# A change to a kernel

A Trainium2 kernel in raw Bass. Each change is traced through the code before it is run; then its result is given, and at the end why.

## The inputs

From the reference program:

~~~python
kernel_name = 'mk_hybrid_d1_jaxref_r8_91c56b'
~~~

The reference program's inputs, by name, type and shape:

~~~text
L0_attn_a_x: float32 [16, 256, 128]
L0_attn_a_W_attn: float32 [128, 384]
L0_attn_a_W_proj: float32 [128, 128]
L0_attn_b_W_in: float32 [128, 512]
L0_attn_b_conv_w: float32 [4, 1, 256]
L0_attn_b_conv_b: float32 [256]
L0_attn_b_W_x: float32 [256, 96]
L0_attn_b_W_dt: float32 [64, 256]
L0_attn_b_b_dt: float32 [256]
L0_attn_b_A_log: float32 [256, 16]
L0_attn_b_D: float32 [256]
L0_attn_b_W_out: float32 [256, 128]
L0_ffn_w_freq_real: float32 [128, 128]
L0_ffn_w_freq_imag: float32 [128, 128]
L0_ffn_bias: float32 [128]
~~~

## The kernel

This version passes the check below.

~~~python
from contextlib import ExitStack
import numpy as np
import concourse.bass as bass
from concourse import mybir
F32 = mybir.dt.float32
BF16 = mybir.dt.bfloat16
ALU = mybir.AluOpType
ACT = mybir.ActivationFunctionType
AX = mybir.AxisListType
P = 128
B, T, C = 16, 256, 128
TT = T // P
NH, HS, NL = 16, 8, 64
NP = NH // 2
POOLED = T // NL
NITER = 6
ZC = NL + HS
VC = HS + 1
DI, DT = 256, 2
NS, RK, KC = 16, 64, 4
NQ = 4
NU = DT * NS // NQ
EPS = 1e-5
LN_MOST = 2.0 ** 62
TAB = {}
_at = 0
for _name, _n in (("ident", P), ("halfones", P), ("cos", P), ("sin", P), ("nsin", P), ("icos", P),
                  ("insin", P), ("headmask", 4), ("part1", 1), ("part2", 1), ("eps", 1), ("one", 1)):
    TAB[_name] = (_at, _at + _n)
    _at += _n
TABW = _at
def shape_tables():
    tab = np.zeros((P, TABW), np.float32)
    p = np.arange(P)
    angle = 2 * np.pi * (np.outer(p, p) % C) / C
    def put(name, a):
        tab[:, TAB[name][0]:TAB[name][1]] = a
    put("ident", np.eye(P))
    put("halfones", (p[:, None] // NL == p[None, :] // NL))
    put("cos", np.cos(angle))
    put("sin", np.sin(angle))
    put("nsin", -np.sin(angle))
    put("icos", np.cos(angle) / C)
    put("insin", -np.sin(angle) / C)
    put("headmask", (p[:, None] // HS % 4 == np.arange(4)[None, :]) / POOLED)
    put("part1", -(p[:, None] // NS >= 1).astype(np.float32))
    put("part2", -(p[:, None] // NS >= 2).astype(np.float32))
    put("eps", EPS)
    put("one", 1.0)
    pick = np.zeros((3 * NS, NS, P), np.float32)
    for r in range(3 * NS):
        pick[r, r % NS, :] = 1.0
    return tab, pick.reshape(3 * NS, NS * P)
class Link:
    def __init__(self, sem, per_batch):
        self.sem, self.per_batch = sem, per_batch
    def start(self, b):
        self.base, self.n = b * self.per_batch, 0
    def __call__(self, eng, ins):
        self.n += 1
        ins.then_inc(self.sem, 1)
        eng.wait_ge(self.sem, self.base + self.n)
def hybrid_layer_kernel(nc, x, W_attn, W_proj, W_in, conv_w, conv_b, W_x, W_dt, b_dt, A_log, D, W_out,
                        w_re, w_im, bias, tab, pick, out):
    ctx = ExitStack()
    with ctx:
        def sb(name, shape, dt=F32):
            return ctx.enter_context(nc.sbuf_tensor(name, shape, dt))
        def sem(name):
            return ctx.enter_context(nc.semaphore(name))
        tb = sb("tb", [P, TABW])
        pick_f = sb("pick_f", [3 * NS, NS * P])
        pick_s = sb("pick_s", [3 * NS, NS, P], BF16)
        wqkv = sb("wqkv", [P, 3 * C])
        wproj = sb("wproj", [P, C])
        win = sb("win", [P, 2 * DI])
        convw_b = sb("convw_b", [P, KC, DI])
        wconv = sb("wconv", [P, KC, DI])
        convb = sb("convb", [P, DT])
        nconvb = sb("nconvb", [P, DT])
        wx = sb("wx", [P, DT, RK + 2 * NS])
        wx3 = sb("wx3", [P, DT, 2, 3, NS])
        wdt = sb("wdt", [RK, DI])
        bdt = sb("bdt", [P, DT])
        negA = sb("negA", [P, DT, NS])
        dskip = sb("dskip", [P, DT])
        wout = sb("wout", [P, DT, C])
        wre = sb("wre", [P, P])
        wim = sb("wim", [P, P])
        fT = sb("fT", [P, 2, P])
        ffnM = sb("ffnM", [P, P])
        bias_b = sb("bias_b", [P, C])
        def const(name):
            return tb[:, TAB[name][0]:TAB[name][1]]
        ident = const("ident")
        xin = sb("xin", [P, TT, C])
        a_st = sb("a_st", [P, TT, 6])
        pause = sb("pause", [P, 1])
        a_mv = sb("a_mv", [P, TT, 2])
        a_rs = sb("a_rs", [P, 4, TT])
        a_xn = sb("a_xn", [P, TT, C])
        a_xT = sb("a_xT", [P, T])
        qkT = sb("qkT", [P, 2, T])
        v1 = sb("v1", [P, TT, NH, VC])
        lm = sb("lm", [P, 2, NL])
        qz = sb("qz", [P, 4, NL])
        kz = sb("kz", [P, 4, NL])
        klu = sb("klu", [P, NL])
        nmaxL = sb("nmaxL", [P, TT * NH])
        EL = sb("EL", [P, 4, TT, 4 * NL])
        ELT = sb("ELT", [P, TT, NP, P])
        nmaxN = sb("nmaxN", [P, NP])
        EN = sb("EN", [P, NP, T])
        ENT = sb("ENT", [P, TT, NP, P])
        nmaxK = sb("nmaxK", [P, NP])
        Ks = sb("Ks", [P, NP, NL])
        sumK = sb("sumK", [P, NP])
        rsumK = sb("rsumK", [P, NP])
        den = sb("den", [P, NP])
        rden = sb("rden", [P, NP])
        Kbd = sb("Kbd", [P, NP, P])
        rsumN = sb("rsumN", [P, NP])
        wv = sb("wv", [P, NP, HS])
        Yz = sb("Yz", [P, NP, ZC])
        Hz = sb("Hz", [P, NP, ZC])
        Mr = sb("Mr", [P, NP, ZC])
        Ybd = sb("Ybd", [P, NP, P])
        Abd = sb("Abd", [P, NP, P])
        zp = sb("zp", [P, NP, 2 * VC])
        rsumL = sb("rsumL", [P, TT * NH])
        yat = sb("yat", [P, TT, NH, HS])
        yT = sb("yT", [P, T])
        x1 = sb("x1", [P, TT, C])
        x1b = sb("x1b", [P, TT, C])
        x2 = sb("x2", [P, TT, C])
        m_st = sb("m_st", [P, TT, 6])
        m_mv = sb("m_mv", [P, TT, 2])
        m_rs = sb("m_rs", [P, 4, TT])
        m_xn = sb("m_xn", [P, TT, C])
        xpT = sb("xpT", [P, KC - 1 + T])
        f_xT = sb("f_xT", [P, T])
        gate = sb("gate", [P, 2, DT, T])
        u = sb("u", [P, DT, T])
        sres = sb("sres", [P, DT, T])
        dlr = sb("dlr", [RK, T])
        bc = sb("bc", [3 * NS, 2, T])
        bch = sb("bch", [3 * NS, 2, T], BF16)
        bcs = sb("bcs", [3 * NS, 2, T], BF16)
        spa = sb("spa", [P, DT, T])
        spp = sb("spp", [P, DT, T])
        delta = sb("delta", [P, DT, T])
        du = sb("du", [P, DT, T])
        c_sb = sb("c_sb", [P, NS, T])
        dA = sb("dA", [P, 2, NQ, T])
        dBu = sb("dBu", [P, 2, NQ, T])
        hst = sb("hst", [P, 2, NQ, T])
        hc = sb("hc", [P, 2, NQ, T])
        ym = sb("ym", [P, DT, T])
        x3 = sb("x3", [P, TT, C])
        x3b = sb("x3b", [P, TT, C])
        x4 = sb("x4", [P, TT, C])
        PA = ctx.enter_context(nc.psum_tensor("PA", [P, 4, 512], F32))
        PM = ctx.enter_context(nc.psum_tensor("PM", [P, 4, 512], F32))
        names = """weights_in tables_in x_in x_out
            pick_cast convw_ready nconvb_ready wx3_ready negA_ready zeros_ready fT_ps fT_sb ffnM_ps ffnM_sb
            a_var a_rs0 a_xn_ready a_xT_ps a_xT_ready qk_ps qk_ready v_ps v_ready lm_ready
            K_ps K_sub K_exp K_ready L_ps L_sub L_exp LT_ps LT_act LT_dve
            N_ps N_max N_exp NT_ps NT_act NT_dve Kbd_ready cy_ps nv_ps Y_ready w_ready z0_ps z_ready
            Ybd_ready sq_ps A_bd M_ready cube_ps YZ_ready zp_ready
            y_ps y_ready yT_ps yT_ready proj_ps x1_ready x1b_ready
            f1_var f1_rs0 f1_xn_ready f1_xT_ps f1_xT_ready f1_ps x2_ready
            m_var m_rs0 m_xn_ready m_xT_ps m_xT_ready in_ps gate_exp gate_cut gate_ready u_ready
            dbl_ps dlr_ready bc_hi bc_ready dt_ps abs_read sp_ready delta_ready du_ready
            b_ps c_ps c_ready dA_ready dBu_ready h_ready hc_ready y_acc ym_ready out_ps x3_ready x3b_ready
            f2_var f2_rs0 f2_xn_ready f2_xT_ps f2_xT_ready f2_ps x4_ready
            dve_a dve_m act_a act_m filled expA""".split()
        S = {n: sem(n) for n in names}
        NW = 15
        dve_a, dve_m = Link(S["dve_a"], 19), Link(S["dve_m"], 14)
        act_a, act_m = Link(S["act_a"], 2), Link(S["act_m"], 4)
        block = ctx.enter_context(nc.Block())
        @block.sync
        def _(sp):
            def load_x(b):
                sp.dma_start(xin[:, :, :], x[bass.ds(b, 1), :, :].rearrange("b (t p) c -> p (b t) c", p=P)
                             ).then_inc(S["x_in"], 16)
            def store(b):
                sp.wait_ge(S["x4_ready"], b + 1)
                sp.dma_start(out[bass.ds(b, 1), :, :].rearrange("b (t p) c -> p (b t) c", p=P), x4[:, :, :]
                             ).then_inc(S["x_out"], 16)
            sp.dma_start(tb[:, :], tab).then_inc(S["tables_in"], 16)
            load_x(0)
            sp.dma_start(pick_f[:, :], pick).then_inc(S["weights_in"], 16)
            sp.dma_start(wqkv[:, :], W_attn).then_inc(S["weights_in"], 16)
            sp.dma_start(wproj[:, :], W_proj).then_inc(S["weights_in"], 16)
            sp.dma_start(wre[:, :], w_re).then_inc(S["weights_in"], 16)
            sp.dma_start(wim[:, :], w_im).then_inc(S["weights_in"], 16)
            sp.dma_start(win[:, :], W_in).then_inc(S["weights_in"], 16)
            sp.dma_start(convw_b[:, :, :], conv_w.rearrange("k a d -> a k d").broadcast_to([P, KC, DI])
                         ).then_inc(S["weights_in"], 16)
            sp.dma_start(convb[:, :], conv_b.rearrange("(t p) -> p t", p=P),
                         allow_slow_non_contiguous=True).then_inc(S["weights_in"], 16)
            sp.dma_start(wx[:, :, :], W_x.rearrange("(t p) r -> p t r", p=P)).then_inc(S["weights_in"], 16)
            sp.dma_start(wdt[:, :], W_dt).then_inc(S["weights_in"], 16)
            sp.dma_start(bdt[:, :], b_dt.rearrange("(t p) -> p t", p=P),
                         allow_slow_non_contiguous=True).then_inc(S["weights_in"], 16)
            sp.dma_start(negA[:, :, :], A_log.rearrange("(t p) n -> p t n", p=P)).then_inc(S["weights_in"], 16)
            sp.dma_start(dskip[:, :], D.rearrange("(t p) -> p t", p=P),
                         allow_slow_non_contiguous=True).then_inc(S["weights_in"], 16)
            sp.dma_start(wout[:, :, :], W_out.rearrange("(t p) c -> p t c", p=P)).then_inc(S["weights_in"], 16)
            sp.dma_start(bias_b[:, :], bias.rearrange("(a c) -> a c", a=1).broadcast_to([P, C])
                         ).then_inc(S["weights_in"], 16)
            with sp.Fori(1, B) as i:
                sp.wait_ge(S["x1_ready"], i)
                load_x(i)
                store(i - 1)
            store(B - 1)
            sp.wait_ge(S["x_out"], 16 * B)
        @block.tensor
        def _(pe):
            pe.wait_ge(S["tables_in"], 16)
            pe.wait_ge(S["weights_in"], 16 * NW)
            pe.matmul(PM[:, 0, 0:P], wre[:, :], const("cos"), start=True, stop=False)
            pe.matmul(PM[:, 0, 0:P], wim[:, :], const("sin"), start=False, stop=True)
            pe.matmul(PM[:, 0, P:2 * P], wim[:, :], const("cos"), start=True, stop=False)
            pe.matmul(PM[:, 0, P:2 * P], wre[:, :], const("nsin"), start=False, stop=True
                      ).then_inc(S["fT_ps"], 1)
            pe.wait_ge(S["fT_sb"], 1)
            pe.matmul(PM[:, 1, 0:P], fT[:, 0, :], const("icos"), start=True, stop=False)
            pe.matmul(PM[:, 1, 0:P], fT[:, 1, :], const("insin"), start=False, stop=True
                      ).then_inc(S["ffnM_ps"], 1)
            def turn(src, bank, done):
                for t in range(TT):
                    mm = pe.transpose(bank[:, t * P:(t + 1) * P], src[:, t, :], ident)
                mm.then_inc(done, 1)
            def front(b):
                pe.wait_ge(S["a_xn_ready"], b + 1)
                turn(a_xn, PA[:, 0, :], S["a_xT_ps"])
                pe.wait_ge(S["a_xT_ready"], b + 1)
                pe.matmul(PA[:, 1, 0:T], wqkv[:, 0:C], a_xT[:, :], start=True, stop=True)
                pe.matmul(PA[:, 1, T:2 * T], wqkv[:, C:2 * C], a_xT[:, :], start=True, stop=True
                          ).then_inc(S["qk_ps"], 1)
                for t in range(TT):
                    mm = pe.matmul(PA[:, 2, t * C:(t + 1) * C], a_xT[:, t * P:(t + 1) * P],
                                   wqkv[:, 2 * C:3 * C], start=True, stop=True)
                mm.then_inc(S["v_ps"], 1)
            def scores_L(b):
                pe.wait_ge(S["lm_ready"], b + 1)
                pe.wait_ge(S["v_ready"], b + 1)
                for t in range(TT):
                    for g in range(4):
                        mm = pe.matmul(PA[:, g, t * T:(t + 1) * T],
                                       qkT[32 * g:32 * g + 32, 0, t * P:(t + 1) * P],
                                       kz[32 * g:32 * g + 32, :, :], start=True, stop=True)
                mm.then_inc(S["L_ps"], 1)
            def scores_K(b):
                pe.wait_ge(S["LT_act"], b + 1)
                pe.wait_ge(S["LT_dve"], b + 1)
                for jp in range(2):
                    for g in range(4):
                        mm = pe.matmul(PA[:, g, jp * NL:(jp + 1) * NL],
                                       qz[32 * g:32 * g + 32, 2 * jp:2 * jp + 2, :],
                                       klu[32 * g:32 * g + 32, :], start=True, stop=True)
                mm.then_inc(S["K_ps"], 1)
            def scores_N(b):
                pe.wait_ge(S["K_sub"], b + 1)
                for jp in range(2):
                    for g in range(4):
                        mm = pe.matmul(PA[:, g, jp * T:(jp + 1) * T],
                                       qz[32 * g:32 * g + 32, 2 * jp:2 * jp + 2, :],
                                       qkT[32 * g:32 * g + 32, 1, :], start=True, stop=True)
                mm.then_inc(S["N_ps"], 1)
            def turn_L(b):
                pe.wait_ge(S["L_exp"], b + 1)
                for t in range(TT):
                    for p in range(NP):
                        mm = pe.transpose(PA[:, 2 * t + p // 4, p % 4 * P:(p % 4 + 1) * P],
                                          EL[:, p // 2, t, p % 2 * P:(p % 2 + 1) * P], ident)
                    mm.then_inc(S["LT_ps"], 1)
            def turn_N(b):
                pe.wait_ge(S["N_exp"], b + 1)
                for t in range(TT):
                    for p in range(NP):
                        mm = pe.transpose(PA[:, 2 * t + p // 4, p % 4 * P:(p % 4 + 1) * P],
                                          EN[:, p, t * P:(t + 1) * P], ident)
                    mm.then_inc(S["NT_ps"], 1)
            def inverse_start(b):
                pe.wait_ge(S["Kbd_ready"], b + 1)
                pe.wait_ge(S["NT_act"], b + 1)
                pe.matmul(PA[:, 0, :], const("halfones"), Ks[:, :, :], start=True, stop=True)
                for p in range(NP):
                    mm = pe.matmul(PA[:, 1, p * NL:(p + 1) * NL], Kbd[:, p, :], Ks[:, p, :],
                                   start=True, stop=True)
                mm.then_inc(S["cy_ps"], 1)
                pe.wait_ge(S["NT_dve"], b + 1)
                for p in range(NP):
                    for t in range(TT):
                        mm = pe.matmul(PA[:, 2, p * 2 * VC:(p + 1) * 2 * VC], ENT[:, t, p, :],
                                       v1[:, t, 2 * p:2 * p + 2, :], start=(t == 0), stop=(t == TT - 1))
                mm.then_inc(S["nv_ps"], 1)
                pe.wait_ge(S["w_ready"], b + 1)
                for p in range(NP):
                    mm = pe.matmul(PA[:, 3, p * HS:(p + 1) * HS], Kbd[:, p, :], wv[:, p, :],
                                   start=True, stop=True)
                mm.then_inc(S["z0_ps"], 1)
            def inverse_step(b, j):
                last = j == NITER - 1
                if j == 0:
                    pe.wait_ge(S["z_ready"], b + 1)
                for e in range(2):
                    pe.wait_ge(S["Ybd_ready"], b * 2 * NITER + 2 * j + e + 1)
                    for p in range(4):
                        q = 4 * e + p
                        mm = pe.matmul(PA[:, e, p * P:p * P + ZC], Ybd[:, q, :], Yz[:, q, :],
                                       start=True, stop=True)
                    mm.then_inc(S["sq_ps"], 1)
                for e in range(2):
                    pe.wait_ge(S["A_bd"], b * 2 * NITER + 2 * j + e + 1)
                    pe.wait_ge(S["M_ready"], b * 2 * NITER + 2 * j + e + 1)
                    c0 = NL if last else 0
                    for p in range(4):
                        q = 4 * e + p
                        mm = pe.matmul(PA[:, 2 + e, p * P + c0:p * P + ZC], Abd[:, q, :], Mr[:, q, c0:ZC],
                                       start=True, stop=True)
                    mm.then_inc(S["cube_ps"], 1)
            def attend(b):
                pe.wait_ge(S["zp_ready"], b + 1)
                for t in range(TT):
                    for p in range(NP):
                        at = (t * NP + p) * 2 * VC
                        mm = pe.matmul(PA[:, 0, at:at + 2 * VC], ELT[:, t, p, :], zp[:, p, :],
                                       start=True, stop=True)
                mm.then_inc(S["y_ps"], 1)
                pe.wait_ge(S["y_ready"], b + 1)
                turn(yat[:, :, :, :].rearrange("p t h d -> p t (h d)"), PA[:, 1, :], S["yT_ps"])
                pe.wait_ge(S["yT_ready"], b + 1)
                for t in range(TT):
                    mm = pe.matmul(PA[:, 2, t * C:(t + 1) * C], yT[:, t * P:(t + 1) * P], wproj[:, :],
                                   start=True, stop=True)
                mm.then_inc(S["proj_ps"], 1)
            def fourier(b, xn, bank_t, xT, bank_y, xn_ready, xT_ps, xT_ready, done):
                pe.wait_ge(xn_ready, b + 1)
                turn(xn, bank_t, xT_ps)
                pe.wait_ge(xT_ready, b + 1)
                for t in range(TT):
                    mm = pe.matmul(bank_y[:, t * C:(t + 1) * C], xT[:, t * P:(t + 1) * P], ffnM[:, :],
                                   start=True, stop=True)
                mm.then_inc(done, 1)
            def fourier1(b):
                fourier(b, a_xn, PA[:, 0, :], a_xT, PA[:, 1, :],
                        S["f1_xn_ready"], S["f1_xT_ps"], S["f1_xT_ready"], S["f1_ps"])
            def mamba_front(b):
                pe.wait_ge(S["m_xn_ready"], b + 1)
                turn(m_xn, PM[:, 0, :], S["m_xT_ps"])
                pe.wait_ge(S["m_xT_ready"], b + 1)
                for d in range(DT):
                    for k in range(KC):
                        pe.matmul(PM[:, 1, d * T:(d + 1) * T], wconv[:, k, d * P:(d + 1) * P],
                                  xpT[:, k:k + T], start=(k == 0), stop=(k == KC - 1))
                for d in range(DT):
                    mm = pe.matmul(PM[:, 2, d * T:(d + 1) * T], win[:, DI + d * P:DI + (d + 1) * P],
                                   xpT[:, KC - 1:KC - 1 + T], start=True, stop=True)
                mm.then_inc(S["in_ps"], 1)
                pe.wait_ge(S["u_ready"], b + 1)
                for d in range(DT):
                    pe.matmul(PM[0:RK, 0, 0:T], wx[:, d, 0:RK], u[:, d, :], start=(d == 0), stop=(d == DT - 1))
                for s in range(2):
                    for d in range(DT):
                        mm = pe.matmul(PM[0:3 * NS, 3, s * T:(s + 1) * T],
                                       wx3[:, d, s, :, :], u[:, d, :],
                                       start=(d == 0), stop=(d == DT - 1))
                mm.then_inc(S["dbl_ps"], 1)
                pe.wait_ge(S["dlr_ready"], b + 1)
                for d in range(DT):
                    mm = pe.matmul(PM[:, 1, d * T:(d + 1) * T], wdt[:, d * P:(d + 1) * P], dlr[:, :],
                                   start=True, stop=True)
                mm.then_inc(S["dt_ps"], 1)
                pe.wait_ge(S["bc_ready"], b + 1)
                pe.wait_ge(S["delta_ready"], b + 1)
            def spread_bc(b, q):
                if q > 0:
                    pe.wait_ge(S["dBu_ready"], b * NU + DT * q)
                for h in range(NQ // 2):
                    for n in range(2):
                        mm = pe.matmul(PM[:, h, n * T:(n + 1) * T], pick_s[:, NQ * q + 2 * h + n, :],
                                       bcs[:, 0, :], start=True, stop=True)
                mm.then_inc(S["b_ps"], 1)
                for h in range(NQ // 2):
                    if q > 0 or h > 0:
                        pe.wait_ge(S["c_ready"], b * NS // 2 + 2 * q + h)
                    for n in range(2):
                        mm = pe.matmul(PM[:, 2, n * T:(n + 1) * T], pick_s[:, NQ * q + 2 * h + n, :],
                                       bcs[:, 1, :], start=True, stop=True)
                    mm.then_inc(S["c_ps"], 1)
            def sum_states(b, k):
                d = k % DT
                pe.wait_ge(S["hc_ready"], b * NU + k + 1)
                for n in range(NQ):
                    mm = pe.matmul(PM[:, 3, d * T:(d + 1) * T], ident, hc[:, k % 2, n, :],
                                   start=(k == 0 and n == 0), stop=(k >= NU - DT and n == NQ - 1),
                                   skip_group_check=True)
                mm.then_inc(S["y_acc"], 1)
            def mamba_out(b):
                pe.wait_ge(S["ym_ready"], b + 1)
                for t in range(TT):
                    for d in range(DT):
                        mm = pe.matmul(PM[:, 0, t * C:(t + 1) * C], ym[:, d, t * P:(t + 1) * P],
                                       wout[:, d, :], start=(d == 0), stop=(d == DT - 1))
                mm.then_inc(S["out_ps"], 1)
                fourier(b, m_xn, PM[:, 1, :], f_xT, PM[:, 2, :],
                        S["f2_xn_ready"], S["f2_xT_ps"], S["f2_xT_ready"], S["f2_ps"])
            def attention(b, unit):
                front(b)
                scores_L(b)
                unit(0)
                turn_L(b)
                scores_K(b)
                scores_N(b)
                unit(1)
                turn_N(b)
                inverse_start(b)
                for j in range(NITER):
                    inverse_step(b, j)
                    unit(2 + j)
            def mamba_unit(b, k):
                if k % DT == 0:
                    spread_bc(b, k // DT)
                if k > 0:
                    sum_states(b, k - 1)
            pe.wait_ge(S["ffnM_sb"], 1)
            pe.wait_ge(S["pick_cast"], 1)
            pe.wait_ge(S["convw_ready"], 1)
            pe.wait_ge(S["wx3_ready"], 1)
            pe.wait_ge(S["zeros_ready"], 1)
            attention(0, lambda k: None)
            attend(0)
            fourier1(0)
            with pe.Fori(1, B) as i:
                mamba_front(i - 1)
                attention(i, lambda k: mamba_unit(i - 1, k))
                sum_states(i - 1, NU - 1)
                mamba_out(i - 1)
                attend(i)
                fourier1(i)
            mamba_front(B - 1)
            for k in range(NU):
                mamba_unit(B - 1, k)
            sum_states(B - 1, NU - 1)
            mamba_out(B - 1)
        @block.scalar
        def _(act):
            def copy(dst, src, scale=1.0):
                return act.activation(dst, src, ACT.Copy, scale=scale)
            def first_rstd(b, link, mv, rs, var, done):
                act.wait_ge(var, b + 1)
                link(act, act.activation(rs[:, 0, :], mv[:, :, 1], ACT.Ln, bias=const("eps")))
                act.activation(rs[:, 1, :], rs[:, 0, :], ACT.Exp, scale=-0.5).then_inc(done, 1)
            act.wait_ge(S["weights_in"], 16 * NW)
            act.wait_ge(S["tables_in"], 16)
            act.activation(negA[:, :, :], negA[:, :, :], ACT.Exp).then_inc(S["expA"], 1)
            act.wait_ge(S["expA"], 1)
            act.activation(negA[:, :, :], negA[:, :, :], ACT.Copy, scale=-1.0).then_inc(S["negA_ready"], 1)
            act.activation(pick_s[:, :, :], pick_f[:, :].rearrange("p (n m) -> p n m", m=P), ACT.Copy
                           ).then_inc(S["pick_cast"], 1)
            act.wait_ge(S["fT_ps"], 1)
            copy(fT[:, :, :], PM[:, 0, 0:2 * P].rearrange("p (a m) -> p a m", m=P)).then_inc(S["fT_sb"], 1)
            act.wait_ge(S["ffnM_ps"], 1)
            copy(ffnM[:, :], PM[:, 1, 0:P]).then_inc(S["ffnM_sb"], 1)
            act.wait_ge(S["negA_ready"], 1)
            act.wait_ge(S["nconvb_ready"], 1)
            act.wait_ge(S["zeros_ready"], 1)
            def front(b):
                act_a.start(b)
                first_rstd(b, act_a, a_mv, a_rs, S["a_var"], S["a_rs0"])
                act.wait_ge(S["a_xT_ps"], b + 1)
                copy(a_xT[:, :], PA[:, 0, 0:T]).then_inc(S["a_xT_ready"], 1)
                act.wait_ge(S["qk_ps"], b + 1)
                copy(qkT[:, :, :], PA[:, 1, :].rearrange("p (a t) -> p a t", a=2)).then_inc(S["qk_ready"], 1)
                act.wait_ge(S["L_sub"], b + 1)
                act.activation(EL[:, :, :, :], EL[:, :, :, :], ACT.Exp).then_inc(S["L_exp"], 1)
            def lifted_L(b):
                act.wait_ge(S["LT_ps"], b * TT + 1)
                copy(ELT[:, 0, :, :], PA[:, 0:2, :].rearrange("p a (q m) -> p (a q) m", m=P)
                     ).then_inc(S["LT_act"], 1)
                act.wait_ge(S["K_sub"], b + 1)
                act.activation(Ks[:, :, :], Ks[:, :, :], ACT.Exp).then_inc(S["K_exp"], 1)
                act.wait_ge(S["N_max"], b + 1)
                for p in range(NP):
                    ins = act.activation(EN[:, p, :], PA[:, p // 2, p % 2 * T:(p % 2 + 1) * T], ACT.Exp,
                                         bias=nmaxN[:, p:p + 1])
                ins.then_inc(S["N_exp"], 1)
            def inverse_start(b):
                act.wait_ge(S["NT_ps"], b * TT + 1)
                copy(ENT[:, 0, :, :], PA[:, 0:2, :].rearrange("p a (q m) -> p (a q) m", m=P)
                     ).then_inc(S["NT_act"], 1)
            def inverse_step(b, j):
                for e in range(2):
                    act.wait_ge(S["M_ready"], b * 2 * NITER + 2 * j + e + 1)
                    for s in range(2):
                        h = slice(s * NL, (s + 1) * NL)
                        ins = copy(Abd[h, 4 * e:4 * e + 4, s * NL:(s + 1) * NL],
                                   PA[h, e, :].rearrange("p (q m) -> p q m", m=P)[:, :, 0:NL], 0.25)
                    ins.then_inc(S["A_bd"], 1)
            def attend(b):
                act.wait_ge(S["yT_ps"], b + 1)
                copy(yT[:, :], PA[:, 1, 0:T]).then_inc(S["yT_ready"], 1)
                first_rstd(b, act_a, a_mv, a_rs, S["f1_var"], S["f1_rs0"])
                act.wait_ge(S["f1_xT_ps"], b + 1)
                copy(a_xT[:, :], PA[:, 0, 0:T]).then_inc(S["f1_xT_ready"], 1)
            def mamba_front(b):
                act_m.start(b)
                first_rstd(b, act_m, m_mv, m_rs, S["m_var"], S["m_rs0"])
                act.wait_ge(S["m_xT_ps"], b + 1)
                copy(xpT[:, KC - 1:KC - 1 + T], PM[:, 0, 0:T]).then_inc(S["m_xT_ready"], 1)
                act.wait_ge(S["in_ps"], b + 1)
                for d in range(DT):
                    act.activation(gate[:, 0, d, :], PM[:, 1, d * T:(d + 1) * T], ACT.Exp,
                                   scale=-1.0, bias=nconvb[:, d:d + 1])
                act.activation(gate[:, 1, :, :], PM[:, 2, :].rearrange("p (d t) -> p d t", t=T), ACT.Exp,
                               scale=-1.0).then_inc(S["gate_exp"], 1)
                act.wait_ge(S["gate_cut"], b + 1)
                link = act_m
                link(act, act.activation(gate[:, :, :, :], gate[:, :, :, :], ACT.Ln, bias=const("one")))
                act.activation(gate[:, :, :, :], gate[:, :, :, :], ACT.Exp, scale=-1.0
                               ).then_inc(S["gate_ready"], 1)
                act.wait_ge(S["dbl_ps"], b + 1)
                copy(dlr[:, :], PM[0:RK, 0, 0:T]).then_inc(S["dlr_ready"], 1)
                copy(bc[:, :, :], PM[0:3 * NS, 3, :].rearrange("p (s t) -> p s t", t=T))
                copy(bch[:, :, :], PM[0:3 * NS, 3, :].rearrange("p (s t) -> p s t", t=T)
                     ).then_inc(S["bc_hi"], 1)
                act.wait_ge(S["dt_ps"], b + 1)
                for d in range(DT):
                    ins = act.activation(spa[:, d, :], PM[:, 1, d * T:(d + 1) * T], ACT.Abs,
                                         bias=bdt[:, d:d + 1])
                ins.then_inc(S["abs_read"], 1)
                act.wait_ge(S["abs_read"], b + 1)
                link(act, act.activation(spa[:, :, :], spa[:, :, :], ACT.Exp, scale=-1.0))
                act.activation(spa[:, :, :], spa[:, :, :], ACT.Ln, bias=const("one")).then_inc(S["sp_ready"], 1)
                act.wait_ge(S["delta_ready"], b + 1)
            def mamba_unit(b, k):
                d, q = k % DT, k // DT
                if k >= 2:
                    act.wait_ge(S["h_ready"], b * NU + k - 1)
                for n in range(NQ):
                    ins = act.activation(dA[:, k % 2, n, 1:T], delta[:, d, 1:T], ACT.Exp,
                                         scale=negA[:, d, NQ * q + n:NQ * q + n + 1])
                ins.then_inc(S["dA_ready"], 1)
                if d == 0:
                    for h in range(NQ // 2):
                        act.wait_ge(S["c_ps"], b * NS // 2 + 2 * q + h + 1)
                        copy(c_sb[:, NQ * q + 2 * h:NQ * q + 2 * h + 2, :],
                             PM[:, 2, :].rearrange("p (n t) -> p n t", t=T)).then_inc(S["c_ready"], 1)
            def mamba_out(b):
                first_rstd(b, act_m, m_mv, m_rs, S["f2_var"], S["f2_rs0"])
                act.wait_ge(S["f2_xT_ps"], b + 1)
                copy(f_xT[:, :], PM[:, 1, 0:T]).then_inc(S["f2_xT_ready"], 1)
            def attention(b, unit):
                front(b)
                unit(0)
                lifted_L(b)
                unit(1)
                inverse_start(b)
                for j in range(NITER):
                    inverse_step(b, j)
                    unit(2 + j)
            attention(0, lambda k: None)
            attend(0)
            with act.Fori(1, B) as i:
                mamba_front(i - 1)
                attention(i, lambda k: mamba_unit(i - 1, k))
                mamba_out(i - 1)
                attend(i)
            mamba_front(B - 1)
            for k in range(NU):
                mamba_unit(B - 1, k)
            mamba_out(B - 1)
        @block.gpsimd
        def _(pool):
            pool.memset(Abd[:, :, :], 0.0)
            pool.memset(zp[:, :, :], 0.0)
            pool.memset(dA[:, :, :, :], 0.0)
            pool.memset(xpT[:, :], 0.0)
            pool.memset(v1[:, :, :, :], 1.0).then_inc(S["filled"], 1)
            pool.wait_ge(S["filled"], 1)
            pool.memset(zp[0:NL, :, HS], 1.0)
            pool.memset(zp[NL:P, :, VC + HS], 1.0).then_inc(S["zeros_ready"], 1)
            def block_diagonal(dst, src):
                n = src.shape[1]
                mask = const("halfones").rearrange("p (s m) -> p s m", m=NL)
                return pool.tensor_tensor(dst.rearrange("p q (s m) -> p q s m", m=NL),
                                          src[:, :, 0:NL].unsqueeze(2).broadcast_to([P, n, 2, NL]),
                                          mask.unsqueeze(1).broadcast_to([P, n, 2, NL]), ALU.mult)
            def inverse_start(b):
                pool.wait_ge(S["K_ready"], b + 1)
                block_diagonal(Kbd[:, :, :], Ks[:, :, :]).then_inc(S["Kbd_ready"], 1)
                pool.wait_ge(S["Y_ready"], b + 1)
                for e in range(2):
                    block_diagonal(Ybd[:, 4 * e:4 * e + 4, :], Yz[:, 4 * e:4 * e + 4, :]
                                   ).then_inc(S["Ybd_ready"], 1)
            def inverse_step(b, j):
                if j < NITER - 1:
                    for e in range(2):
                        pool.wait_ge(S["YZ_ready"], b * 2 * (NITER - 1) + 2 * j + e + 1)
                        block_diagonal(Ybd[:, 4 * e:4 * e + 4, :], Yz[:, 4 * e:4 * e + 4, :]
                                       ).then_inc(S["Ybd_ready"], 1)
            def biased(b, dst, src, ready, done):
                pool.wait_ge(ready, b + 1)
                pool.tensor_tensor(dst[:, :, :], src[:, :, :], bias_b[:, :].unsqueeze(1).broadcast_to([P, TT, C]),
                                   ALU.add).then_inc(done, 1)
            def mamba_front(b):
                pool.wait_ge(S["delta_ready"], b + 1)
                pool.tensor_tensor(du[:, :, :], delta[:, :, :], u[:, :, :], ALU.mult).then_inc(S["du_ready"], 1)
            def mamba_unit(b, k):
                d, q = k % DT, k // DT
                pool.wait_ge(S["h_ready"], b * NU + k + 1)
                pool.wait_ge(S["c_ready"], b * NS // 2 + 2 * q + 2)
                if k >= 2:
                    pool.wait_ge(S["y_acc"], b * NU + k - 1)
                pool.tensor_tensor(hc[:, k % 2, :, :], hst[:, k % 2, :, :], c_sb[:, NQ * q:NQ * (q + 1), :],
                                   ALU.mult).then_inc(S["hc_ready"], 1)
            def attention(b, unit):
                unit(0)
                unit(1)
                inverse_start(b)
                for j in range(NITER):
                    inverse_step(b, j)
                    unit(2 + j)
            pool.wait_ge(S["weights_in"], 16 * NW)
            pool.wait_ge(S["tables_in"], 16)
            attention(0, lambda k: None)
            biased(0, x1b, x1, S["x1_ready"], S["x1b_ready"])
            with pool.Fori(1, B) as i:
                mamba_front(i - 1)
                attention(i, lambda k: mamba_unit(i - 1, k))
                biased(i - 1, x3b, x3, S["x3_ready"], S["x3b_ready"])
                biased(i, x1b, x1, S["x1_ready"], S["x1b_ready"])
            mamba_front(B - 1)
            for k in range(NU):
                mamba_unit(B - 1, k)
            biased(B - 1, x3b, x3, S["x3_ready"], S["x3b_ready"])
        @block.vector
        def _(dve):
            dve.wait_ge(S["weights_in"], 16 * NW)
            dve.wait_ge(S["tables_in"], 16)
            dve.tensor_tensor(wconv[:, :, :], convw_b[:, :, :],
                              win[:, 0:DI].unsqueeze(1).broadcast_to([P, KC, DI]), ALU.mult
                              ).then_inc(S["convw_ready"], 1)
            for s in range(2):
                for r in range(3):
                    ins = dve.tensor_copy(wx3[:, :, s, r, :], wx[:, :, RK + s * NS:RK + (s + 1) * NS])
            ins.then_inc(S["wx3_ready"], 1)
            dve.tensor_scalar(nconvb[:, :], convb[:, :], -1.0, None, ALU.mult).then_inc(S["nconvb_ready"], 1)
            def statistics(b, link, src, st, mv, done):
                for t in range(TT):
                    ins = dve.bn_stats(st[:, t, :], src[:, t, :])
                link(dve, ins)
                dve.memset(pause[:, :], 0.0)
                for t in range(TT):
                    ins = dve.bn_aggr(mv[:, t, :], st[:, t, :])
                ins.then_inc(done, 1)
            def normalise(b, link, src, mv, rs, rs0, dst, done):
                dve.wait_ge(rs0, b + 1)
                link(dve, dve.tensor_tensor(rs[:, 2, :], rs[:, 1, :], rs[:, 1, :], ALU.mult))
                link(dve, dve.scalar_tensor_tensor(out=rs[:, 3, :], in0=mv[:, :, 1], scalar=EPS,
                                                   in1=rs[:, 2, :], op0=ALU.add, op1=ALU.mult))
                link(dve, dve.tensor_scalar(rs[:, 2, :], rs[:, 3, :], -0.5, 1.5, ALU.mult, ALU.add))
                link(dve, dve.tensor_tensor(rs[:, 3, :], rs[:, 2, :], rs[:, 1, :], ALU.mult))
                for t in range(TT):
                    ins = dve.tensor_scalar(dst[:, t, :], src[:, t, :], mv[:, t, 0:1], rs[:, 3, t:t + 1],
                                            ALU.subtract, ALU.mult)
                ins.then_inc(done, 1)
            def spread(ap, n):
                return ap.unsqueeze(2).broadcast_to([ap.shape[0], ap.shape[1], n])
            def front(b):
                dve_a.start(b)
                dve.wait_ge(S["x_in"], 16 * b + 16)
                statistics(b, dve_a, xin, a_st, a_mv, S["a_var"])
                normalise(b, dve_a, xin, a_mv, a_rs, S["a_rs0"], a_xn, S["a_xn_ready"])
                dve.wait_ge(S["v_ps"], b + 1)
                dve.tensor_copy(v1[:, :, :, 0:HS].rearrange("p t h d -> p (t h) d"),
                                PA[:, 2, 0:T].rearrange("p (t d) -> p t d", d=HS)
                                ).then_inc(S["v_ready"], 1)
                dve.wait_ge(S["qk_ready"], b + 1)
                dve_a(dve, dve.tensor_reduce(lm[:, :, :].rearrange("p a l -> p (a l)"),
                                             qkT[:, :, :].rearrange("p a (l r) -> p (a l) r", r=POOLED),
                                             AX.X, ALU.add))
                dve.tensor_tensor(qz[:, :, :], lm[:, 0, :].unsqueeze(1).broadcast_to([P, 4, NL]),
                                  spread(const("headmask"), NL), ALU.mult)
                dve.tensor_scalar(klu[:, :], lm[:, 1, :], 1.0 / POOLED, None, ALU.mult)
                dve.tensor_tensor(kz[:, :, :], lm[:, 1, :].unsqueeze(1).broadcast_to([P, 4, NL]),
                                  spread(const("headmask"), NL), ALU.mult).then_inc(S["lm_ready"], 1)
                dve.wait_ge(S["L_ps"], b + 1)
                flat = PA[:, :, :].rearrange("p a (j m) -> p (a j) m", m=NL)
                dve_a(dve, dve.tensor_reduce(nmaxL[:, :], flat, AX.X, ALU.max, negate=True))
                dve.tensor_tensor(EL[:, :, :, :].rearrange("p g t (j m) -> p (g t j) m", m=NL), flat,
                                  spread(nmaxL[:, :], NL), ALU.add).then_inc(S["L_sub"], 1)
            def softmax_K(b):
                dve.wait_ge(S["LT_ps"], b * TT + 2)
                dve.tensor_copy(ELT[:, 1, :, :], PA[:, 2:4, :].rearrange("p a (q m) -> p (a q) m", m=P)
                                ).then_inc(S["LT_dve"], 1)
                dve.wait_ge(S["K_ps"], b + 1)
                sc = PA[:, :, 0:2 * NL].rearrange("p g (j m) -> p g j m", m=NL)
                dve_a(dve, dve.tensor_reduce(nmaxK[:, :].rearrange("p (g j) -> p g j", j=2), sc,
                                             AX.X, ALU.max, negate=True))
                dve.tensor_tensor(Ks[:, :, :].rearrange("p (g j) m -> p g j m", j=2), sc,
                                  nmaxK[:, :].rearrange("p (g j) -> p g j", j=2).unsqueeze(3)
                                  .broadcast_to([P, 4, 2, NL]), ALU.add).then_inc(S["K_sub"], 1)
                dve.wait_ge(S["N_ps"], b + 1)
                dve.tensor_reduce(nmaxN[:, :], PA[:, :, :].rearrange("p g (j t) -> p (g j) t", t=T),
                                  AX.X, ALU.max, negate=True).then_inc(S["N_max"], 1)
                dve.wait_ge(S["K_exp"], b + 1)
                dve_a(dve, dve.tensor_reduce(sumK[:, :], Ks[:, :, :], AX.X, ALU.add))
                dve_a(dve, dve.reciprocal(rsumK[:, :], sumK[:, :]))
                dve.tensor_tensor(Ks[:, :, :], Ks[:, :, :], spread(rsumK[:, :], NL), ALU.mult
                                  ).then_inc(S["K_ready"], 1)
            def inverse_start(b):
                dve.wait_ge(S["NT_ps"], b * TT + 2)
                dve.tensor_copy(ENT[:, 1, :, :], PA[:, 2:4, :].rearrange("p a (q m) -> p (a q) m", m=P)
                                ).then_inc(S["NT_dve"], 1)
                dve.wait_ge(S["cy_ps"], b + 1)
                dve_a(dve, dve.tensor_reduce(den[:, :], PA[:, 0, :].rearrange("p (q m) -> p q m", m=NL),
                                             AX.X, ALU.max))
                dve_a(dve, dve.reciprocal(rden[:, :], den[:, :]))
                dve.tensor_tensor(Yz[:, :, 0:NL], PA[:, 1, :].rearrange("p (q m) -> p q m", m=NL),
                                  spread(rden[:, :], NL), ALU.mult).then_inc(S["Y_ready"], 1)
                dve.wait_ge(S["nv_ps"], b + 1)
                nv = PA[:, 2, 0:NP * 2 * VC].rearrange("p (q c) -> p q c", c=2 * VC)
                for s in range(2):
                    ins = dve.reciprocal(rsumN[s * NL:(s + 1) * NL, :], nv[s * NL:(s + 1) * NL, :, s * VC + HS])
                dve_a(dve, ins)
                for s in range(2):
                    ins = dve.tensor_tensor(wv[s * NL:(s + 1) * NL, :, :],
                                            nv[s * NL:(s + 1) * NL, :, s * VC:s * VC + HS],
                                            spread(rsumN[s * NL:(s + 1) * NL, :], HS), ALU.mult)
                ins.then_inc(S["w_ready"], 1)
                dve.wait_ge(S["z0_ps"], b + 1)
                dve.tensor_tensor(Yz[:, :, NL:ZC], PA[:, 3, 0:NP * HS].rearrange("p (q c) -> p q c", c=HS),
                                  spread(rden[:, :], HS), ALU.mult).then_inc(S["z_ready"], 1)
                dve.wait_ge(S["z_ready"], b + 1)
            def inverse_step(b, j):
                last = j == NITER - 1
                c0 = NL if last else 0
                for e in range(2):
                    dve.wait_ge(S["sq_ps"], b * 2 * NITER + 2 * j + e + 1)
                    q = slice(4 * e, 4 * e + 4)
                    au = PA[:, e, :].rearrange("p (q m) -> p q m", m=P)[:, :, c0:ZC]
                    dve.scalar_tensor_tensor(out=Hz[:, q, c0:ZC], in0=au, scalar=-15.0 / 13.0,
                                             in1=Yz[:, q, c0:ZC], op0=ALU.mult, op1=ALU.add)
                    dve.scalar_tensor_tensor(out=Mr[:, q, c0:ZC], in0=Yz[:, q, c0:ZC], scalar=-7.0,
                                             in1=au, op0=ALU.mult, op1=ALU.add
                                             ).then_inc(S["M_ready"], 1)
                for e in range(2):
                    dve.wait_ge(S["cube_ps"], b * 2 * NITER + 2 * j + e + 1)
                    q = slice(4 * e, 4 * e + 4)
                    cu = PA[:, 2 + e, :].rearrange("p (q m) -> p q m", m=P)
                    if last:
                        for s in range(2):
                            h = slice(s * NL, (s + 1) * NL)
                            ins = dve.scalar_tensor_tensor(out=zp[h, q, s * VC:s * VC + HS],
                                                           in0=Hz[h, q, NL:ZC], scalar=3.25,
                                                           in1=cu[h, :, NL:ZC], op0=ALU.mult, op1=ALU.subtract)
                        if e == 1:
                            ins.then_inc(S["zp_ready"], 1)
                    else:
                        dve.scalar_tensor_tensor(out=Yz[:, q, :], in0=Hz[:, q, :], scalar=3.25,
                                                 in1=cu[:, :, 0:ZC], op0=ALU.mult, op1=ALU.subtract
                                                 ).then_inc(S["YZ_ready"], 1)
            def attend(b):
                dve.wait_ge(S["y_ps"], b + 1)
                yp = PA[:, 0, 0:TT * NH * VC].rearrange("p (t c) -> p t c", c=VC)
                dve_a(dve, dve.reciprocal(rsumL[:, :], yp[:, :, HS]))
                dve.tensor_tensor(yat[:, :, :, :].rearrange("p t h d -> p (t h) d"), yp[:, :, 0:HS],
                                  spread(rsumL[:, :], HS), ALU.mult).then_inc(S["y_ready"], 1)
                dve.wait_ge(S["proj_ps"], b + 1)
                dve.tensor_tensor(x1[:, :, :], xin[:, :, :], PA[:, 2, 0:T].rearrange("p (t c) -> p t c", c=C),
                                  ALU.add).then_inc(S["x1_ready"], 1)
                dve.wait_ge(S["x1_ready"], b + 1)
                statistics(b, dve_a, x1, a_st, a_mv, S["f1_var"])
                normalise(b, dve_a, x1, a_mv, a_rs, S["f1_rs0"], a_xn, S["f1_xn_ready"])
                dve.wait_ge(S["f1_ps"], b + 1)
                dve.wait_ge(S["x1b_ready"], b + 1)
                dve.tensor_tensor(x2[:, :, :], x1b[:, :, :], PA[:, 1, 0:T].rearrange("p (t c) -> p t c", c=C),
                                  ALU.add).then_inc(S["x2_ready"], 1)
            def mamba_front(b):
                dve_m.start(b)
                dve.wait_ge(S["x2_ready"], b + 1)
                statistics(b, dve_m, x2, m_st, m_mv, S["m_var"])
                normalise(b, dve_m, x2, m_mv, m_rs, S["m_rs0"], m_xn, S["m_xn_ready"])
                dve.wait_ge(S["gate_exp"], b + 1)
                dve.tensor_scalar(gate[:, :, :, :], gate[:, :, :, :], LN_MOST, None, ALU.min
                                  ).then_inc(S["gate_cut"], 1)
                dve.wait_ge(S["gate_ready"], b + 1)
                for d in range(DT):
                    ins = dve.scalar_tensor_tensor(out=u[:, d, :], in0=PM[:, 1, d * T:(d + 1) * T],
                                                   scalar=convb[:, d:d + 1], in1=gate[:, 0, d, :],
                                                   op0=ALU.add, op1=ALU.mult)
                ins.then_inc(S["u_ready"], 1)
                dve.tensor_tensor(sres[:, :, :], PM[:, 2, :].rearrange("p (d t) -> p d t", t=T),
                                  gate[:, 1, :, :], ALU.mult)
                dve.wait_ge(S["bc_hi"], b + 1)
                dve_m(dve, dve.scalar_tensor_tensor(out=bc[:, :, :], in0=bch[:, :, :],
                                                    scalar=const("part1")[0:3 * NS, :], in1=bc[:, :, :],
                                                    op0=ALU.mult, op1=ALU.add))
                dve_m(dve, dve.tensor_copy(bch[:, :, :], bc[:, :, :]))
                dve.scalar_tensor_tensor(out=bcs[:, :, :], in0=bch[:, :, :],
                                         scalar=const("part2")[0:3 * NS, :], in1=bc[:, :, :],
                                         op0=ALU.mult, op1=ALU.add).then_inc(S["bc_ready"], 1)
                dve.wait_ge(S["abs_read"], b + 1)
                for d in range(DT):
                    ins = dve.tensor_scalar(spp[:, d, :], PM[:, 1, d * T:(d + 1) * T], bdt[:, d:d + 1], 0.0,
                                            ALU.add, ALU.max)
                dve_m(dve, ins)
                dve.wait_ge(S["sp_ready"], b + 1)
                dve.tensor_tensor(delta[:, :, :], spp[:, :, :], spa[:, :, :], ALU.add
                                  ).then_inc(S["delta_ready"], 1)
                dve.wait_ge(S["du_ready"], b + 1)
            def mamba_unit(b, k):
                d, q = k % DT, k // DT
                if d == 0:
                    dve.wait_ge(S["b_ps"], b * NS // NQ + q + 1)
                if k >= 2:
                    dve.wait_ge(S["h_ready"], b * NU + k - 1)
                dve.tensor_tensor(dBu[:, k % 2, :, :], PM[:, 0:2, :].rearrange("p a (n t) -> p (a n) t", t=T),
                                  du[:, d, :].unsqueeze(1).broadcast_to([P, NQ, T]), ALU.mult
                                  ).then_inc(S["dBu_ready"], 1)
                dve.wait_ge(S["dBu_ready"], b * NU + k + 1)
                dve.wait_ge(S["dA_ready"], b * NU + k + 1)
                if k >= 2:
                    dve.wait_ge(S["hc_ready"], b * NU + k - 1)
                dve.tensor_tensor_scan(hst[:, k % 2, :, :].rearrange("p n t -> p (n t)"),
                                       dA[:, k % 2, :, :].rearrange("p n t -> p (n t)"),
                                       dBu[:, k % 2, :, :].rearrange("p n t -> p (n t)"),
                                       0.0, ALU.mult, ALU.add).then_inc(S["h_ready"], 1)
            def mamba_out(b):
                dve.wait_ge(S["y_acc"], b * NU + NU)
                for d in range(DT):
                    ins = dve.scalar_tensor_tensor(out=ym[:, d, :], in0=u[:, d, :], scalar=dskip[:, d:d + 1],
                                                   in1=PM[:, 3, d * T:(d + 1) * T], op0=ALU.mult, op1=ALU.add)
                dve_m(dve, ins)
                dve.tensor_tensor(ym[:, :, :], ym[:, :, :], sres[:, :, :], ALU.mult).then_inc(S["ym_ready"], 1)
                dve.wait_ge(S["out_ps"], b + 1)
                dve.tensor_tensor(x3[:, :, :], x2[:, :, :], PM[:, 0, 0:T].rearrange("p (t c) -> p t c", c=C),
                                  ALU.add).then_inc(S["x3_ready"], 1)
                dve.wait_ge(S["x3_ready"], b + 1)
                statistics(b, dve_m, x3, m_st, m_mv, S["f2_var"])
                normalise(b, dve_m, x3, m_mv, m_rs, S["f2_rs0"], m_xn, S["f2_xn_ready"])
                dve.wait_ge(S["f2_ps"], b + 1)
                dve.wait_ge(S["x3b_ready"], b + 1)
                if not isinstance(b, int) or b > 0:
                    dve.wait_ge(S["x_out"], 16 * b)
                dve.tensor_tensor(x4[:, :, :], x3b[:, :, :], PM[:, 2, 0:T].rearrange("p (t c) -> p t c", c=C),
                                  ALU.add).then_inc(S["x4_ready"], 1)
            def attention(b, unit):
                front(b)
                unit(0)
                softmax_K(b)
                unit(1)
                inverse_start(b)
                for j in range(NITER):
                    inverse_step(b, j)
                    unit(2 + j)
            dve.wait_ge(S["zeros_ready"], 1)
            attention(0, lambda k: None)
            attend(0)
            with dve.Fori(1, B) as i:
                mamba_front(i - 1)
                attention(i, lambda k: mamba_unit(i - 1, k))
                mamba_out(i - 1)
                attend(i)
            mamba_front(B - 1)
            for k in range(NU):
                mamba_unit(B - 1, k)
            mamba_out(B - 1)
            print("links", dve_a.n, dve_m.n, act_a.n, act_m.n)
_INS = ['L0_attn_a_x', 'L0_attn_a_W_attn', 'L0_attn_a_W_proj', 'L0_attn_b_W_in', 'L0_attn_b_conv_w',
        'L0_attn_b_conv_b', 'L0_attn_b_W_x', 'L0_attn_b_W_dt', 'L0_attn_b_b_dt', 'L0_attn_b_A_log',
        'L0_attn_b_D', 'L0_attn_b_W_out', 'L0_ffn_w_freq_real', 'L0_ffn_w_freq_imag', 'L0_ffn_bias']
def kernel(**inputs):
    import numpy as _np
    import concourse.bacc as _bacc
    from concourse import mybir as _mybir
    from concourse.bass_utils import run_bass_kernel_spmd as _run
    nc = _bacc.Bacc("TRN2", target_bir_lowering=False, num_devices=1)
    tab, pick = shape_tables()
    arrays, args = {}, []
    for name, a in [(n, inputs[n]) for n in _INS] + [("tab", tab), ("pick", pick)]:
        a = _np.ascontiguousarray(a)
        arrays[f"in_{name}"] = a
        args.append(nc.dram_tensor(f"in_{name}", a.shape, _mybir.dt.from_np(a.dtype), kind="ExternalInput").ap())
    args.append(nc.dram_tensor("out_x", (B, T, C), F32, kind="ExternalOutput").ap())
    hybrid_layer_kernel(nc, *args)
    r = _run(nc, [arrays], core_ids=[0])
    return r.results[0]["out_x"]
~~~

## The check

Each version is built for the chip and then run in the instruction-level simulator with its race detector on. The run must end, and the outputs must be finite and agree with the reference within bounds. A version can fail by a data race, a semaphore race, a deadlock, NaN or inf, wrong values, a read of memory that it has not written, or a refusal by the build. The simulator fills memory that was never written with NaN and refuses most reads of bytes that still belong to an earlier tile.

## Change 1, to the kernel above

~~~diff
--- before.py
+++ after.py
@@ -210,7 +210,11 @@
             sp.dma_start(wout[:, :, :], W_out.rearrange("(t p) c -> p t c", p=P)).then_inc(S["weights_in"], 16)
             sp.dma_start(bias_b[:, :], bias.rearrange("(a c) -> a c", a=1).broadcast_to([P, C])
                          ).then_inc(S["weights_in"], 16)
-            with sp.Fori(1, B) as i:
+            sp.wait_ge(S["x1_ready"], 1)
+            load_x(1)
+            store(0)
+            with sp.Fori(2, B) as i:
+                sp.wait_ge(S["x_out"], 16 * (i - 1))
                 sp.wait_ge(S["x1_ready"], i)
                 load_x(i)
                 store(i - 1)
@@ -846,8 +850,6 @@
                 normalise(b, dve_m, x3, m_mv, m_rs, S["f2_rs0"], m_xn, S["f2_xn_ready"])
                 dve.wait_ge(S["f2_ps"], b + 1)
                 dve.wait_ge(S["x3b_ready"], b + 1)
-                if not isinstance(b, int) or b > 0:
-                    dve.wait_ge(S["x_out"], 16 * b)
                 dve.tensor_tensor(x4[:, :, :], x3b[:, :, :], PM[:, 2, 0:T].rearrange("p (t c) -> p t c", c=C),
                                   ALU.add).then_inc(S["x4_ready"], 1)
             def attention(b, unit):
@@ -871,7 +873,6 @@
             for k in range(NU):
                 mamba_unit(B - 1, k)
             mamba_out(B - 1)
-            print("links", dve_a.n, dve_m.n, act_a.n, act_m.n)
 _INS = ['L0_attn_a_x', 'L0_attn_a_W_attn', 'L0_attn_a_W_proj', 'L0_attn_b_W_in', 'L0_attn_b_conv_w',
         'L0_attn_b_conv_b', 'L0_attn_b_W_x', 'L0_attn_b_W_dt', 'L0_attn_b_b_dt', 'L0_attn_b_A_log',
         'L0_attn_b_D', 'L0_attn_b_W_out', 'L0_ffn_w_freq_real', 'L0_ffn_w_freq_imag', 'L0_ffn_bias']
~~~

### Trace

1. The diff, in order.
 - Hunk 1 (`@block.sync`): batch 1 is peeled as `wait_ge(x1_ready, 1)`, `load_x(1)`, `store(0)`. The loop becomes `Fori(2, B)` and gains `sp.wait_ge(S["x_out"], 16 * (i - 1))` ahead of `load_x(i)`. It touches xin, x4, x_in, x_out, x1_ready and x4_ready.
 - Hunk 2 (`mamba_out` on `dve`): the conditional `dve.wait_ge(S["x_out"], 16 * b)` before the write of `x4` goes away.
 - Hunk 3: a print goes away.

2. Peeling: does every batch still load and store once? Loads are 0, 1, then i = 2..15, which is 16. Stores are 0, then i-1 = 1..14, then `store(B - 1)` = 15, which is 16. The closing `wait_ge(x_out, 16 * B)` is 256 = 16 stores of 16. Integer arguments to `bass.ds(b, 1)` already occur in `load_x(0)` and `store(B - 1)`, and the looped arguments keep their form. The counts agree.

3. Deadlock on the new SP wait? At i = 2 it needs 16, from store(0), issued just before. At i = 8 it needs 112 = stores 0..6, the last issued at trip 7. At i = 15 it needs 224 = stores 0..13. Each awaited store is already issued, and its completion depends on no engine. store(i-2) itself waits for `x4_ready` >= i-1, which DVE raises in its trip i-1; that trip needs x_in of load(i-1), issued before the store. No cycle.

4. Can the new wait be met by the wrong increments? The Trainium skill warns that two DMAs in flight sharing a semaphore can fill an intermediate count. At the wait of trip i exactly i-1 stores have been issued, and the threshold is their full total, so only complete arrival meets it. After the loop, stores 14 and 15 may overlap, but the only remaining wait is 256, the full total.

5. xin: could load(i) overwrite live data? `load_x(i)` still follows `x1_ready` >= i, raised by the DVE add that last reads xin for batch i-1. The `x_in` threshold in `front`, `16 * b + 16`, still counts all loads issued. Ordered.

6. x4 inside the loop. The removed wait kept DVE from writing x4 for batch b until stores 0..b-1 had finished reading it. What replaces it? DVE trip i runs `attention(i, ...)`, whose `front` waits `x_in` >= 16i+16, and then `mamba_out(i - 1)` writes x4.
 - i = 1 writes batch 0, with no earlier store.
 - i = 2: load(2) was issued after `x_out` >= 16, so store(0) is done; DVE waits x_in >= 48 and then writes x4 for batch 1.
 - i = 8: load(8) follows `x_out` >= 112, covering stores 0..6; then batch 7 is written.
 - i = 15: load(15) follows `x_out` >= 224, covering stores 0..13; then batch 14 is written.
 The chain through load(i) closes every looped write.

7. The last write of x4 lies outside the loop: `mamba_front(B - 1)`, eight `mamba_unit(B - 1, k)`, `mamba_out(B - 1)`. Batch 15 needs store(14) to have finished. SP issues store(14) at the end of trip 15, after load(15), so x_in >= 256 says nothing about it. There is no load(16). What DVE waits on afterwards (x2_ready, gate, bc, abs, sp, du, b_ps, dA, hc, y_acc, out_ps, f2 and x3b_ready among them) is all raised by compute engines.

8. Could another engine carry the edge? PE, ACT and Pool wait on no `x_out`. Pool's `biased` waits for x3_ready only. SP after store(14) waits `x4_ready` >= 16 and then x_out 256; the first is raised by the very x4 write in question. SP signals nobody. So the DMA reading x4 for store(14) and the DVE `tensor_tensor(x4[:, :, :], ...)` of batch 15 have no ordering edge. The old wait was `x_out` >= 240 here, exactly that edge.

9. Does the long time between the two accesses help? DVE runs `attend(15)` and a full Mamba pass in between, so the values are likely intact, but elapsed time orders nothing. The Trainium skill's DMA page gives only the completion semaphore as proof that a transfer is finished.

10. Weighing: loop trips are covered transitively, with neither deadlock nor ambiguous count. The uncovered pair is x4 read by store(14) against x4 written for batch 15, absent an edge on every schedule. The forecast is a data race report at the last batch, with wrong values improbable.

Verdict before the run: it fails with a data race (chance of passing: 6 in 100).

### Result

The version failed with a data race.

~~~text
RaceCondition: Single-core race (core 0)
WRITE(x4) without proper synchronization with prior op READ(x4) that updates x_out to 240, but this WRITE only waited on x_out >= 224. The prior op is SDMA packets on HWDGE queue of SP (qSPDynamicHW) engines 0,1,2,3,4,5,6,7,8,9,10,11,12,13,14,15 (#46 on engine 0).
Prior Instruction I-94 :  SP DMACopy out=[dt.float32@out_x_set:R[SP_tmp_92][[128, 128], [16384, 2], [1, 128]], R64[SP_bcreg1_lo:SP_bcreg1_hi]] in=[dt.float32@x4_set:[[256, 128], [128, 2], [1, 128]], R64[SP_bcreg1_lo:SP_bcreg1_hi]] queue=qSPDynamicHW mode=Copy oob_is_err=True cce_op=AluOpType.bypass single_packet=False ant_dge_precooked=True  update:S[x_out]+=16
Current Instruction I-2263 : DVE TensorTensor wait:S[x3b_ready]>=16 out=[dt.float32@x4_set:[[256, 128], [1, 256]]] in=[dt.float32@x3b_set:[[256, 128], [1, 256]], dt.float32@PM_set+1024:[[2048, 128], [1, 256]]] op=AluOpType.add  update:S[x4_ready]++1
~~~

## Trying a fix

Steps 7 and 8 found this fault. The prior READ is `store(14)`, whose completion brings `x_out` to 240; the current WRITE is the `x4` add for batch 15. The 224 reached DVE through `load(15)`. A direct DVE wait can supply 240.

~~~diff
--- before.py
+++ after.py
@@ -873,4 +873,5 @@
             for k in range(NU):
                 mamba_unit(B - 1, k)
+            dve.wait_ge(S["x_out"], 16 * (B - 1))
             mamba_out(B - 1)
 _INS = ['L0_attn_a_x', 'L0_attn_a_W_attn', 'L0_attn_a_W_proj', 'L0_attn_b_W_in', 'L0_attn_b_conv_w',
~~~

The new wait asks for all 15 stores, 0 to 14, before the last `x4` write. `store(14)` needs only `x4_ready` >= 15, raised in the last DVE trip, so no cycle forms. `store(15)` is issued after the write that follows the wait, so it cannot fill the count early. The looped writes keep their edge through `load(i)` and already passed the detector up to this point. A hidden later fault is the small remaining risk. Chance of passing: 96 in 100.

The patched version passed the check.

The run confirms that a DVE wait for 240 closes the race and that no other fault was hidden behind it; it was not run on a chip. The patch cures the fault with slightly more order than needed. The wait stands before all of `mamba_out(B - 1)`, so it gives up the overlap of `store(14)` with the `ym` and `x3` work there, though only the `x4` add needs it. The looped writes stay without a direct wait.

## Why change 1 failed

A buffer that a DMA reads may be rewritten by a compute engine only after that DMA's completion count, or other proof that it is complete, has reached the engine, directly or through a chain. Before the change, `dve.wait_ge(S["x_out"], 16 * b)` gave DVE the completion count directly at every batch after the first, the one after the loop included.

A chip has the same missing edge: by the Trainium skill's DMA page, only the full completion count shows that a transfer is done. Damage needs the store to outlast a whole Mamba pass, which is improbable; not run.

The trace in hindsight. The forecast was right. Step 7 decided it: the last `x4` write lies outside the loop and "There is no load(16)". Step 8 excluded every other carrier and named the old threshold. Recounted: 16 loads, 16 stores, 112 at trip 8, 224 at trip 15, 256 at the end. The result bears out steps 7 and 8; the patched version, which keeps the SP hunk and adds no wait inside the loop, supports steps 2 to 6 on the peeling, the new wait and the looped writes. Step 9's view that values are likely intact stays untested.

To carry over. When a direct wait is replaced by a chain through another queue's later transfer, check the last trip and the code after the loop, where the transfer that carried the edge may no longer be issued.
